# A change to a kernel

A Trainium2 kernel in raw Bass. Each change is traced through the code before it is run; then its result is given, and at the end why.

## The inputs

From the reference program:

~~~python
kernel_name = 'mk_adj_resnorm_d4_adj_512_6e130a'
~~~

The reference program's inputs, by name, type and shape:

~~~text
x: float32 [128, 64, 512]
adj: int32 [64, 64]
L0_gnn_W: float32 [512, 1024]
L0_gnn_b: float32 [512]
L1_gnn_W_heads: float32 [4, 512, 512]
L1_gnn_a_heads: float32 [4, 1024]
L1_gnn_W_out: float32 [2048, 512]
L1_gnn_a_out: float32 [1024]
L1_gnn_w1: float32 [512, 512]
L1_gnn_b1: float32 [512]
L1_gnn_w2: float32 [512, 512]
L1_gnn_b2: float32 [512]
L1_gnn_ln_gamma: float32 [512]
L1_gnn_ln_beta: float32 [512]
L2_gnn_W: float32 [512, 512]
L2_gnn_a_src: float32 [512]
L2_gnn_a_dst: float32 [512]
L3_gnn_W: float32 [512, 512]
L3_gnn_a_src: float32 [512]
L3_gnn_a_dst: float32 [512]
~~~

## The kernel

This version passes the check below. Parts that the changes do not touch are left out, as marked.

~~~python
from contextlib import ExitStack
import concourse.bass as bass
from concourse import mybir
F32 = mybir.dt.float32
F32R = mybir.dt.float32r
I32 = mybir.dt.int32
ALU = mybir.AluOpType
ACT = mybir.ActivationFunctionType
AX_X = mybir.AxisListType.X
P = 128
D = 512
KC = D // P
NODES = 64
HEADS = 4
# ... lines 15 to 19 left out
def ge(eng, sem, value):
    if not isinstance(value, int) or value > 0:
        eng.wait_ge(sem, value)
def capped(n, most):
    return min(n, most) if isinstance(n, int) else n
def split_passes(hi_lhs, lo_lhs, hi_rhs, lo_rhs):
    return ((hi_lhs, hi_rhs), (hi_lhs, lo_rhs), (lo_lhs, hi_rhs))
def product(nc, out, lhs, rhs, chunks, first=True, last=True):
    n = len(chunks)
    for c, (kl, kr) in enumerate(chunks):
        passes = split_passes(lhs[0][:, kl, :], lhs[1][:, kl, :], rhs[0][:, kr, :], rhs[1][:, kr, :])
        for q, (a, b) in enumerate(passes):
            ins = nc.tensor.matmul(out, a, b, start=first and c == 0 and q == 0,
                                   stop=last and c == n - 1 and q == 2)
    return ins
class Attention:
    def __init__(self, nc, mem, ctx, name, heads, slope, scores_psum, turned_psum, mask=None, f_parts=1):
        def sb(n, shape, dt=F32):
            return mem.enter_context(nc.sbuf_tensor(f"{name}_{n}", shape, dt))
        def sem(n):
            return ctx.enter_context(nc.semaphore(f"{name}_{n}"))
        self.heads, self.slope, self.mask = heads, slope, mask
        self.f_parts = f_parts
# ... lines 43 to 49 stand in the diff
        self.peak = sb("peak", [P, heads])
        self.total = sb("total", [P, heads])
        self.inv = sb("inv", [P, heads])
        self.prob = sb("prob", [P, heads, 2, NODES])
# ... lines 54 to 59 stand in the diff
        self.prob_ready, self.turned_done, self.turned_ready = (
# ... lines 61 to 78 stand in the diff
        dve.wait_ge(self.f_ready, self.f_parts * (t + 1))
        ge(dve, self.exp_ready, t)
        nc.vector.tensor_tensor(self.e1[:], self.scores_psum.rearrange("p (h j) -> p h j", h=self.heads),
                                self.f[:, self.heads:, None].to_broadcast(shape), ALU.add
                                ).then_inc(self.summed, 1)
        dve.wait_ge(self.summed, t + 1)
        nc.vector.scalar_tensor_tensor(self.e2[:], self.e1[:], self.slope, self.e1[:], ALU.mult, ALU.max
                                       ).then_inc(self.leaky, 1)
        dve.wait_ge(self.leaky, t + 1)
        nc.vector.memset(self.pause[:], 0.0)
        nc.vector.copy_predicated(self.e2[:], self.mask[:, None, :].to_broadcast(shape),
                                  fill[:, 0:1, None].to_broadcast(shape)).then_inc(self.masked, 1)
        dve.wait_ge(self.masked, t + 1)
        nc.vector.tensor_reduce(self.peak[:], self.e2[:], AX_X, ALU.max, negate=True
                                ).then_inc(self.peaked, 1)
    def act_exp(self, nc, act, t):
        ge(act, self.prob_ready, t)
        act.wait_ge(self.peaked, t + 1)
        ge(act, self.inverted, t)
        nc.scalar.activation(self.ex[:, 0, :], self.e2[:, 0, :], ACT.Exp, bias=self.peak[:],
                             accum_out=self.total[:]).then_inc(self.exp_ready, 1)
    def dve_after_exp(self, nc, dve, t):
        dve.wait_ge(self.exp_ready, t + 1)
        ge(dve, self.prob_ready, t)
        nc.vector.reciprocal(self.inv[:], self.total[:]).then_inc(self.inverted, 1)
    def pool_prob(self, nc, pool, t):
# ... lines 105 to 107 left out
        for g in range(2):
            ins = nc.gpsimd.tensor_tensor(self.prob[:, :, g, :], self.ex[:],
                                          self.inv[:, :, None].to_broadcast([P, self.heads, NODES]), ALU.mult)
        ins.then_inc(self.prob_ready, 1)
    def pe_turn(self, nc, pe, t, ident):
        pe.wait_ge(self.prob_ready, t + 1)
        ge(pe, self.turned_ready, 2 * t)
        for h in range(self.heads):
            ins = nc.tensor.transpose(self.turned_psum[:, h, :],
                                      self.prob[:, h, :, :].rearrange("p g j -> p (g j)"), ident[:])
        ins.then_inc(self.turned_done, 1)
    def act_turned(self, nc, act, t):
        act.wait_ge(self.turned_done, t + 1)
        if isinstance(t, int) and t == 0:
            act.wait_ge(self.zeroed, 1)
        for g in range(2):
            r = slice(g * NODES, (g + 1) * NODES)
            nc.scalar.copy(self.turned[r, :, r], self.turned_psum[r, :, r]).then_inc(self.turned_ready, 1)
class HeadAttention:
    def __init__(self, nc, mem, ctx, name, kept, diag, ones, mask):
        def sb(n, shape, dt=F32):
            return mem.enter_context(nc.sbuf_tensor(f"{name}_{n}", shape, dt))
        def sem(n):
            return ctx.enter_context(nc.semaphore(f"{name}_{n}"))
        self.mask = mask
        self.scores_psum = self.turned_psum = self.prob = None
        self.shape = [P, HEADS, NODES]
        self.f = sb("f", [P, 2, 2 * HEADS])
        self.diag, self.ones = diag[:], ones
        self.e1, self.ex = kept[:, 2], kept[:, 3]
        self.f_halves = sb("f_halves", [P, 2 * HEADS], F32R)
        self.peak = sb("peak", [P, HEADS])
        self.total = sb("total", [P, HEADS])
        self.inv = sb("inv", [P, HEADS])
# ... lines 142 to 148 stand in the diff
        self.totalled, self.inverted, self.prob_ready = sem("totalled"), sem("inverted"), sem("prob_ready")
        self.turned_done, self.turned_ready = sem("turned_done"), sem("turned_ready")
    def pool_diag(self, nc, pool, t, p, j, i64):
        pool.wait_ge(self.f_ready[j], 8 * p + HEADS)
# ... lines 153 to 163 stand in the diff
                                ALU.mult).then_inc(self.diag_ready, 1)
    def pe_scores(self, nc, pe, t, same_graph):
        pe.wait_ge(self.diag_ready, t + 1)
        ge(pe, self.summed, t)
        for half in range(2):
            ins = nc.tensor.matmul(self.scores_psum, same_graph[:].bitcast(F32R),
                                   self.diag[:, half * HEADS:(half + 1) * HEADS, :].rearrange("p h j -> p (h j)"),
                                   start=half == 0, stop=half == 1)
        ins.then_inc(self.scores_done, 1)
    def dve_before_exp(self, nc, dve, t, p, j, fill):
        dve.wait_ge(self.scores_done, t + 1)
        dve.wait_ge(self.f_ready[j], 8 * p + 2 * HEADS)
        ge(dve, self.exp_ready, t)
        nc.vector.tensor_tensor(self.e1, self.scores_psum.rearrange("p (h j) -> p h j", h=HEADS),
                                self.f[:, j, HEADS:, None].to_broadcast(self.shape), ALU.add
                                ).then_inc(self.summed, 1)
        dve.wait_ge(self.summed, t + 1)
        nc.vector.scalar_tensor_tensor(self.e1, self.e1, SLOPE_L1, self.e1, ALU.mult, ALU.max
                                       ).then_inc(self.leaky, 1)
        dve.wait_ge(self.leaky, t + 1)
        nc.vector.memset(self.pause[:], 0.0)
        nc.vector.copy_predicated(self.e1, self.mask[:, None, :].to_broadcast(self.shape),
                                  fill[:, 0:1, None].to_broadcast(self.shape)).then_inc(self.masked, 1)
# ... lines 187 to 189 left out
        nc.vector.tensor_tensor(self.e1, self.e1, self.peak[:, :, None].to_broadcast(self.shape),
                                ALU.subtract).then_inc(self.shifted, 1)
# ... lines 192 to 202 left out
    def pool_prob(self, nc, pool, t):
        pool.wait_ge(self.inverted, t + 1)
        ge(pool, self.turned_done, t)
        for g in range(2):
            ins = nc.gpsimd.tensor_tensor(self.prob[:, :, g, :], self.ex,
                                          self.inv[:, :, None].to_broadcast(self.shape), ALU.mult)
        ins.then_inc(self.prob_ready, 1)
    def pe_turn(self, nc, pe, t, ident):
        pe.wait_ge(self.prob_ready, t + 1)
        ge(pe, self.turned_ready, 2 * t)
        for h in range(HEADS):
            ins = nc.tensor.transpose(self.turned_psum[:, h, :],
                                      self.prob[:, h, :, :].rearrange("p g j -> p (g j)"), ident[:])
        ins.then_inc(self.turned_done, 1)
    def act_turned(self, nc, act, t, p, j, agg_done):
        act.wait_ge(self.turned_done, t + 1)
        ge(act, agg_done, 4 * (p - 1) + 2 + j + 1)
        for g in range(2):
            r = slice(g * NODES, (g + 1) * NODES)
            nc.scalar.copy(self.turned[r, j, :, :], self.turned_psum[r, :, r]).then_inc(self.turned_ready, 1)
class Norm:
    def __init__(self, nc, ctx, name, shifted=False):
        def sb(n, shape):
            return ctx.enter_context(nc.sbuf_tensor(f"{name}_{n}", shape, F32))
        def sem(n):
            return ctx.enter_context(nc.semaphore(f"{name}_{n}"))
# ... lines 229 to 246 left out
    def pool_rstd(self, nc, pool, t, used, consts):
# ... lines 248 to 250 left out
        if self.shifted:
            nc.gpsimd.tensor_tensor(self.less[:], self.mv[:, 0:1], consts[:, 2:3], ALU.mult
# ... lines 253 to 257 left out
        if self.shifted:
            pool.wait_ge(self.rstd_ready, t + 1)
            pool.wait_ge(self.less_ready, t + 1)
            nc.gpsimd.tensor_tensor(self.shift[:], self.less[:], self.rstd[:], ALU.mult
                                    ).then_inc(self.shift_ready, 1)
class SlotAttention:
    def __init__(self, nc, ctx, name, slot, cols, scores_psum, turned_psum):
        def sem(n):
            return ctx.enter_context(nc.semaphore(f"{name}_{n}"))
        def piece(at, width):
            return slot[:, at:at + width].rearrange("p (h n) -> p h n", h=1)
        self.scores_psum, self.turned_psum = scores_psum, turned_psum
        self.diag, self.e1, self.e2, self.ex = (piece(k * NODES, NODES) for k in range(4))
        self.prob = slot[:, 4 * NODES:6 * NODES].rearrange("p (h g n) -> p h g n", h=1, g=2)
        self.turned = piece(6 * NODES, P)
        self.f, self.peak, self.total, self.inv = cols[:, 0:2], cols[:, 8:9], cols[:, 16:17], cols[:, 24:25]
        self.zeroed, self.f_ready, self.diag_ready = sem("zeroed"), sem("f_ready"), sem("diag_ready")
        self.scores_done, self.summed, self.leaky = sem("scores_done"), sem("summed"), sem("leaky")
# ... lines 276 to 291 left out
    def act_turned(self, nc, act, t):
# ... lines 293 to 295 left out
        for g in range(2):
            r = slice(g * NODES, (g + 1) * NODES)
            nc.scalar.copy(self.turned[r, :, r], self.turned_psum[r, :, r]).then_inc(self.turned_ready, 1)
class SlotNorm:
    def __init__(self, nc, ctx, name, cols, shifted=False):
        def sem(n):
            return ctx.enter_context(nc.semaphore(f"{name}_{n}"))
# ... lines 303 to 318 left out
    def pool_rstd(self, nc, pool, t, used, consts):
        pool.wait_ge(self.mv_ready, t + 1)
        nc.gpsimd.tensor_tensor(self.veps, self.mv[:, 1:2], consts[:, 0:1], ALU.add).then_inc(self.veps_ready, 1)
        if self.shifted:
            nc.gpsimd.tensor_tensor(self.less, self.mv[:, 0:1], consts[:, 2:3], ALU.mult
# ... lines 324 to 327 left out
        if self.shifted:
            pool.wait_ge(self.rstd_ready, t + 1)
            pool.wait_ge(self.less_ready, t + 1)
            nc.gpsimd.tensor_tensor(self.shift, self.less, self.rstd, ALU.mult).then_inc(self.shift_ready, 1)
def gnn_stack_kernel(nc, x, x_turned, adj, W0T, b0, Wh, ah, Wo, ao, w1, b1, w2, b2, gamma, beta,
                     W2, a2s, a2d, W3, a3s, a3d, out):
    B, N, _ = x.shape
# ... lines 335 to 345 left out
    with ExitStack() as top:
        def sb(n, shape, dt=F32):
            return top.enter_context(nc.sbuf_tensor(n, shape, dt))
        def sem(n):
            return top.enter_context(nc.semaphore(n))
# ... lines 351 to 353 left out
        ones = sb("ones", [P, P])
        VB = (HEADS + 2) * KC
        v_cols = sb("v_cols", [P, VB, 2])
        same_graph = sb("same_graph", [P, P])
        i64 = sb("i64", [P, NODES])
        norm_consts = sb("norm_consts", [P, 3])
        fill1 = sb("fill1", [P, 1])
        mask1 = sb("mask1", [P, NODES], I32)
        bias23 = sb("bias23", [P, NODES])
# ... lines 363 to 366 left out
        diag_halves = sb("ah_diag", [P, 2 * HEADS, NODES], F32R)
        sb("above_diag", [P, 2 * HEADS * NODES])
# ... lines 369 to 373 left out
        at = HeadAttention(nc, top, top, "ah", kept, diag_halves, ones, mask1)
# ... lines 375 to 381 left out
        with ExitStack() as ctx:
            def sb(n, shape, dt=F32):
                return ctx.enter_context(nc.sbuf_tensor(n, shape, dt))
            def sem(n):
                return ctx.enter_context(nc.semaphore(n))
# ... lines 387 to 402 left out
            adj_i = sb("adj_i", [P, NODES], I32)
            adj_bd, zero_f, adj_f = z[:, 0:P], z[:, P:P + NODES], z[:, P + NODES:2 * P]
# ... lines 405 to 408 left out
            wj_psum = ctx.enter_context(nc.psum_tensor("wj_psum", [P, D], F32))
            wi_psum = [ctx.enter_context(nc.psum_tensor(f"wi_psum{b}", [P, D], F32)) for b in range(2)]
            nb_psum = [ctx.enter_context(nc.psum_tensor(f"nb_psum{b}", [P, D], F32)) for b in range(2)]
            junk = ctx.enter_context(nc.psum_tensor("junk0", [P, D], F32))
            early_turn = ctx.enter_context(nc.psum_tensor("early_turn", [P, KC, P], F32))
# ... lines 414 to 417 left out
            at.scores_psum = early_scores[:, 0:HEADS * NODES]
# ... lines 419 to 460 left out
            def _(sp):
                sp.dma_start(xf[0][:], turned_rows(0)).then_inc(turned_loaded[0], 16)
                for g in range(2):
                    sp.dma_start(adj_i[g * NODES:(g + 1) * NODES, :], adj).then_inc(small_loaded, 16)
# ... lines 465 to 475 left out
                def step(t, r, q, G):
                    late = isinstance(G, int) and G >= HEADS
                    if q is not None and r == 0:
                        ge(sp, v_part, 2 * q)
                        for k in range(2):
                            a = ((a2d, a2s), (a3d, a3s))[G - HEADS][k] if late else ah[
                                bass.ds(G, 1), k * D:(k + 1) * D].rearrange("a o -> (a o)")
                            sp.dma_start(a_pair[:, k, :], a.partition_broadcast(P)).then_inc(pair_loaded, 16)
                    if q is not None and r % 2 == 0:
                        ge(sp, v_part, 2 * q)
                        source = (W2, W3)[G - HEADS][q % KC * P:(q % KC + 1) * P, :] if late else rows(Wh_rows, q)
# ... lines 487 to 502 left out
            def _(pool):
                nc.gpsimd.memset(ident[:], 0.0).then_inc(zeros_set, 1)
                nc.gpsimd.memset(i64[:], 0.0).then_inc(zeros_set, 1)
                nc.gpsimd.memset(adj_bd, 0.0).then_inc(zeros_set, 1)
                nc.gpsimd.memset(same_graph[:], 0.0).then_inc(zeros_set, 1)
# ... lines 508 to 510 left out
                nc.gpsimd.memset(ones[:], 1.0).then_inc(consts_set, 1)
                pool.wait_ge(zeros_set, 4)
                for g in range(2):
                    r = slice(g * NODES, (g + 1) * NODES)
                    pool.wait_ge(zeros_set, 4 + g)
                    nc.gpsimd.memset(same_graph[r, r], 1.0).then_inc(consts_set, 1)
                    pool.wait_ge(consts_set, 6 + g)
                    nc.gpsimd.affine_select(out=i64[:], in_=i64[:], compare_op=ALU.not_equal, fill=1.0,
                                            base=-g * NODES, pattern=[[-1, NODES]], channel_multiplier=1
# ... lines 520 to 532 left out
                def split_lo(q):
                    pool.wait_ge(big_hi_ready, q + 1)
                    nc.gpsimd.tensor_tensor(big_lo[:, bass.ds(q, 1), :], stage[:, None, :],
                                            big_hi[:, bass.ds(q, 1), :].bitcast(F32), ALU.subtract
# ... lines 537 to 541 left out
                def early(t):
                    if t == 52:
                        at.pool_diag(nc, pool, 0, 0, 0, i64)
                    if t == 54:
                        at.pool_diag(nc, pool, 1, 0, 1, i64)
# ... lines 547 to 629 left out
            def _(dve):
# ... lines 631 to 636 left out
                nc.vector.tensor_scalar(bias23[:], adj_f, 0.0, MASKED_L23, ALU.is_equal, ALU.mult
                                        ).then_inc(setup_step, 1)
                nc.vector.tensor_scalar(zero_f, adj_f, 0.0, None, ALU.is_equal).then_inc(setup_step, 1)
                for g in range(2):
                    r = slice(g * NODES, (g + 1) * NODES)
# ... lines 642 to 645 left out
                nc.vector.tensor_scalar(gate[:], none[:], -1.0, 1.0, ALU.mult, ALU.add).then_inc(setup_step, 1)
                dve.wait_ge(bd_turned, 1)
                nc.vector.tensor_copy(adj_T[:], nb_psum[1][:, 0:P]).then_inc(adj_T_ready, 1)
                def x_lo(t, b):
                    dve.wait_ge(xT_hi_ready, t + 1)
                    nc.vector.tensor_tensor(xT[b][1][:], xf[b][:], xT[b][0][:].bitcast(F32), ALU.subtract
                                            ).then_inc(xT_lo_ready, 1)
                for k in range(2 * KC // WP):
                    first = (k * WP + KC) % (2 * KC)
                    dve.wait_ge(w0_hi_ready, k + 1)
                    nc.vector.tensor_tensor(w0[1][:, first:first + WP, :], w0f[k],
                                            w0[0][:, first:first + WP, :].bitcast(F32),
                                            ALU.subtract).then_inc(w0_lo_ready, 1)
                    if k == 0:
                        x_lo(0, 0)
                    if k == 1:
                        dve.wait_ge(b0_loaded, 16)
                        nc.vector.tensor_scalar(db[:], db[:], deg[:], None, ALU.mult).then_inc(setup_step, 1)
                def keep_f(i):
# ... lines 665 to 668 left out
                    for half in range(2):
                        nc.vector.tensor_copy(at.f[:, j, (1 - half) * HEADS:(2 - half) * HEADS],
                                              early_f[:, half * HEADS:(half + 1) * HEADS]
# ... lines 672 to 683 left out
                def step(t, r, q, G):
# ... lines 685 to 689 left out
                    nc.vector.tensor_tensor(wj[1][:], wj_psum[:], wj[0][:].bitcast(F32), ALU.subtract
                                            ).then_inc(wj_lo_ready, 1)
                    if q is not None:
# ... lines 693 to 697 left out
                        nc.vector.tensor_tensor_reduce(
                            out=junk[:], in0=v_stage[:], in1=a_pair[:, b, :], scale=1.0, scalar=0.0,
                            op0=ALU.mult, op1=ALU.add,
# ... lines 701 to 709 left out
                    nc.vector.scalar_tensor_tensor(z[:], wi_psum[b][:], deg[:], xb[:], ALU.mult, ALU.add
# ... lines 711 to 721 left out
            def _(pe):
                def products(t, r):
# ... lines 724 to 727 left out
                    for part in range(2):
# ... lines 729 to 731 left out
                        ins = product(nc, wj_psum[:], xT[b], w0, chunks, first=part == 0, last=part == 1)
                    ins.then_inc(wj_done, 1)
                    ge(pe, own_ready, t - 1)
                    for part in range(2):
# ... lines 736 to 738 left out
                        ins = product(nc, wi_psum[b][:], xT[b], w0, chunks, first=part == 0, last=part == 1)
                    ins.then_inc(wi_done, 1)
# ... lines 741 to 753 left out
                def turn_early(i):
# ... lines 755 to 757 left out
                    for c in range(KC):
                        ins = nc.tensor.transpose(early_turn[:, c, :], early_x[:, c * P:(c + 1) * P], ident[:])
                    ins.then_inc(early_turned, 1)
                def dots_early(i):
                    pe.wait_ge(early_kept, i + 1)
                    for c in range(KC):
                        ins = nc.tensor.matmul(early_f.rearrange("p (k h) -> p k h", k=2), early_xT[:, c, :],
                                               v_cols[:, 0:HEADS * KC, :].rearrange("p (h c) k -> p c k h", c=KC)[:, c],
                                               start=c == 0, stop=c == KC - 1)
                    ins.then_inc(early_f_done, 1)
                for t in range(T - 16, T):
# ... lines 769 to 772 left out
                    if t == 54:
                        at.pe_scores(nc, pe, 0, same_graph)
                    if t == 56:
                        at.pe_scores(nc, pe, 1, same_graph)
# ... lines 777 to 781 left out
        with ExitStack() as ctx:
            early = ExitStack()
            def sb(n, shape, dt=F32):
                return early.enter_context(nc.sbuf_tensor(n, shape, dt))
            def sem(n):
                return ctx.enter_context(nc.semaphore(n))
            def pb(n, shape):
                return ctx.enter_context(nc.psum_tensor(n, shape, F32))
# ... lines 790 to 812 left out
            SO, SH, ST = NODES, P, 3 * P
            at.prob = sb("ah_prob", [P, HEADS, 2, NODES])
            at.scores_psum = smallp[:, SH:SH + HEADS * NODES]
            at.turned_psum = shared[:].rearrange("p (h n) -> p h n", h=HEADS)
            ao_ = Attention(nc, early, ctx, "ao", 1, SLOPE_L1, smallp[:, SO:SO + NODES],
# ... lines 818 to 830 left out
                sem("cols_loaded"), sem("att_hi_made"), sem("att_lo_made"), sem("att_b2_made"),
# ... lines 832 to 836 left out
            def late(n, shape, dt=F32):
                return ctx.enter_context(nc.sbuf_tensor(n, shape, dt))
            w_hi = late("w_hi", [P, 4 * KC, D], F32R)
            attS = [(late("att_hi0", [P, KC, 2 * P], F32R), late("att_lo0", [P, KC, 2 * P], F32R))]
            stage = [w_first, late("w_second", [P, KC, D])]
            h1, still_first = late("h1", [P, D]), late("still_first", [P, D])
            h1T_hi0, g3_terms = late("h1T_hi0", [P, KC, 2 * P], F32R), late("g3_terms", [P, 2, D])
            h1T = [(h1T_hi0, late("h1T_lo0", [P, KC, 2 * P], F32R))]
            w_lo = late("w_lo", [P, 4 * KC, D], F32R)
            att = [late(f"att{b}", [P, D]) for b in range(2)]
            x1 = [late(f"x1r{b}", [P, D]) for b in range(2)]
            x1b, y, z1 = late("x1b", [P, D]), late("y", [P, D]), late("z1", [P, D])
            x2 = [late(f"x2_{r}", [P, D]) for r in range(R)]
            cols = late("cols", [P, D])
            x3 = [late(f"x3_{r}", [P, D]) for r in range(R)]
            res, gamma_row, beta_row = late("res", [P, D]), late("gamma_row", [P, D]), late("beta_row", [P, D])
            h1T.append((late("h1T_hi1", [P, KC, 2 * P], F32R), late("h1T_lo1", [P, KC, 2 * P], F32R)))
            g2_agg = (late("g2_agg_hi", [P, KC, P], F32R), late("g2_agg_lo", [P, KC, P], F32R))
            g3_rows = late("g3_v_row", [P, 2, D])
            attS.append((late("att_hi1", [P, KC, 2 * P], F32R), late("att_lo1", [P, KC, 2 * P], F32R)))
            g3_agg = (late("g3_agg_hi", [P, KC, P], F32R), late("g3_agg_lo", [P, KC, P], F32R))
            g3_z = late("g3_z", [P, D])
            still_layer1 = late("still_layer1", [P, TAIL])
            g2_rows, g2_terms, g2_z = late("g2_v_row", [P, 2, D]), late("g2_terms", [P, 2, D]), late("g2_z", [P, D])
            diag_v = [late(f"diag_v{k}", [P, KC, P]) for k in range(2)]
            g2_own, g3_own = late("g2_own", [P, D]), late("g3_own", [P, D])
            still_out, b1_col = late("still_out", [P, 552]), late("b1_col", [P, KC])
            bank_b = hp[0]
            agg_2, agg_3 = (bank.rearrange("p (c n) -> p c n", c=KC) for bank in (agg[:, 0, :], shared[:]))
            small_2, small_3 = agg[:, 1, :], smallp[:]
            n_y = SlotNorm(nc, ctx, "ny", cols[:, 0:64])
            n_1 = SlotNorm(nc, ctx, "n1", cols[:, 64:128], shifted=True)
            class Gat:
                def __init__(self, name, q, agg, small, sums, own, at, rows, terms, aggS, z):
                    self.q, self.agg, self.sums = q, agg, sums
                    self.att = SlotAttention(nc, ctx, name, own, cols[:, at:at + 64], small[:, 0:NODES],
                                             small[:, NODES:NODES + P].rearrange("p (h n) -> p h n", h=1))
                    self.norm = SlotNorm(nc, ctx, name + "_n", cols[:, at + 64:at + 128], shifted=True)
                    self.v_row, self.terms, self.aggS, self.z = rows, terms, aggS, z
                    self.agg_done, self.agg_hi_ready, self.agg_lo_ready = (
                        sem(name + "_agg_done"), sem(name + "_agg_hi_ready"), sem(name + "_agg_lo_ready"))
                    self.sums_done, self.z_ready, self.x_ready = (
                        sem(name + "_sums_done"), sem(name + "_z_ready"), sem(name + "_x_ready"))
                    self.diag_v_ready, self.v_spread, self.v_ready, self.terms_ready = (
                        sem(name + "_diag_v_ready"), sem(name + "_v_spread"), sem(name + "_v_ready"),
                        sem(name + "_terms_ready"))
            g2 = Gat("g2", 2 * KC, agg_2, small_2, wop[0], g2_own, 128, g2_rows, g2_terms, g2_agg, g2_z)
            g3 = Gat("g3", 3 * KC, agg_3, small_3, wop[1], g3_own, 256, g3_rows, g3_terms, g3_agg, g3_z)
            g2.wide, g3.wide = wop, (wop[1], shared)
            weights = (w1, w2, W2, W3)
            w_loaded = [sem(f"w_loaded{b}") for b in range(2)]
            w_hi_parts, w_lo_parts, rows_loaded = sem("w_hi_parts"), sem("w_lo_parts"), sem("rows_loaded")
            att_loaded = [sem(f"att_loaded{b}") for b in range(2)]
# ... lines 890 to 935 left out
            def _(sp):
# ... lines 937 to 944 left out
                sp.dma_start(b1_col[:], b1.rearrange("(c p) -> p c", p=P), allow_slow_non_contiguous=True).then_inc(cols_loaded, 16)
# ... lines 946 to 1051 left out
            def _(pool):
                nc.gpsimd.sem_clear(layer0_sems)
                ao_.pool_zero(nc)
                def products_of(t, p, j, ks):
                    for k in ks:
# ... lines 1057 to 1064 left out
                        nc.gpsimd.tensor_tensor(terms[:, k % TR, :], xd[:], v_row[:, k, :], ALU.mult
                                                ).then_inc(terms_ready, 1)
                def split_att(s, j):
                    pool.wait_ge(att_hi_made, s + 1)
                    nc.gpsimd.tensor_tensor(who[j][:].bitcast(F32R), attT[:], att_hi[:].bitcast(F32), ALU.subtract
                                            ).then_inc(att_lo_made, 1)
                    if isinstance(s, int) and s == 0:
                        pool.wait_ge(cols_loaded, 32)
                    pool.wait_ge(att_lo_made, s + 1)
                    nc.gpsimd.tensor_tensor(attT[:].rearrange("p (c n) -> p c n", c=KC),
                                            attT[:].rearrange("p (c n) -> p c n", c=KC),
                                            b2_col[:, :, None].to_broadcast([P, KC, P]), ALU.add
                                            ).then_inc(att_b2_made, 1)
                def step(p):
                    m = p - 1
                    if pair(p + 1):
                        if later(p):
                            products_of(2 * p + 3, p + 1, 1, range(2, 4))
                        at.pool_prob(nc, pool, 2 * p + 2)
                        if later(p):
                            products_of(2 * p + 3, p + 1, 1, range(4, 5))
                    if pair(p - 2):
                        split_att(2 * (p - 2) + 1, 1)
                    if pair(p + 1):
                        if later(p):
                            products_of(2 * p + 3, p + 1, 1, range(5, 6))
                        at.pool_diag(nc, pool, 2 * p + 3, p + 1, 1, i64)
# ... lines 1092 to 1098 stand in the diff
                    if fresh(p + 2):
                        products_of(2 * p + 4, p + 2, 0, range(0, 2))
                    if pair(m):
                        ao_.pool_prob(nc, pool, 2 * m)
                    if pair(p + 1):
                        at.pool_prob(nc, pool, 2 * p + 3)
# ... lines 1105 to 1111 stand in the diff
                        at.pool_diag(nc, pool, 2 * p + 4, p + 2, 0, i64)
                    if pair(m):
                        ao_.pool_prob(nc, pool, 2 * m + 1)
                    if fresh(p + 2):
                        products_of(2 * p + 4, p + 2, 0, range(6, NV))
                    if pair(m):
                        split_att(2 * m, 0)
                    if pair(p + 2):
                        products_of(2 * p + 5, p + 2, 1, range(0, 2))
                at.pool_diag(nc, pool, 2, 1, 0, i64)
                run(pool, step, first=0)
                def products3(g, t, k, x, ready):
                    if isinstance(t, int) and t == 0:
                        pool.wait_ge(g.v_ready, 2)
                    pool.wait_ge(ready, t + 1)
                    ge(pool, g.att.f_ready, 2 * t + k - 1)
                    nc.gpsimd.tensor_tensor(g.terms[:, k, :], x, g.v_row[:, k, :], ALU.mult
                                            ).then_inc(g.terms_ready, 1)
                def diag3(g, t):
                    pool.wait_ge(g.att.f_ready, 2 * t + 1)
                    ge(pool, g.att.scores_done, t)
                    nc.gpsimd.tensor_tensor(g.att.diag[:, 0, :], i64[:],
                                            g.att.f[:, 0:1].to_broadcast([P, NODES]), ALU.mult
# ... lines 1135 to 1142 left out
                    if live(n, 1):
                        n_y.pool_rstd(nc, pool, n - 1, z1_ready, norm_consts)
                    if live(n, 6):
                        g3.norm.pool_rstd(nc, pool, n - 6, g3.x_ready, norm_consts)
                    if live(n, 1):
                        n_1.pool_rstd(nc, pool, n - 1, x2_ready, norm_consts)
                    if live(n, 0):
                        shift_x1(n, r)
                    if live(n, 3):
                        g2.norm.pool_rstd(nc, pool, n - 3, g2.x_ready, norm_consts)
                    if live(n, 1):
                        for k in range(2):
                            products3(g2, n - 1, k, x2[(r - 1) % R][:], x2_ready)
                        diag3(g2, n - 1)
                    if live(n, 3):
                        for k in range(2):
                            products3(g3, n - 3, k, x3[(r - 3) % R][:], g2.x_ready)
                    if isinstance(n, int) and n == 2:
                        split_att(T - 1, 1)
                m = PAIRS - 1
                split_att(2 * m - 1, 1)
                g2.att.pool_zero(nc)
# ... lines 1165 to 1173 stand in the diff
                n_y.pool_rstd(nc, pool, 0, z1_ready, norm_consts)
                n_1.pool_rstd(nc, pool, 0, x2_ready, norm_consts)
                for k in range(2):
                    products3(g2, 0, k, x2[0][:], x2_ready)
                diag3(g2, 0)
                shift_x1(1, 1)
                split_att(2 * m, 0)
                pool.wait_ge(wo_done, 8 * PAIRS)
                run3(pool, step3)
            @block.scalar
            def _(act):
                def dots(t, p, j, ks):
                    for k in ks:
                        if k == 0:
                            ge(act, at.diag_ready, t - 1)
                        if k == HEADS:
                            ge(act, at.summed, t - 1)
                        act.wait_ge(terms_ready, NV * (t - EARLY) + k + 1)
                        nc.scalar.activation(terms[:, k % TR, :], terms[:, k % TR, :], ACT.Identity,
                                             accum_out=at.f[:, j, k:k + 1]).then_inc(at.f_ready[j], 1)
                def y_hi(p, q, j, side):
                    act.wait_ge(agg_done, 4 * p + 2 * q + j + 1)
# ... lines 1196 to 1201 left out
                def exp(k, half):
                    act.wait_ge(h_done, 2 * k + half + 1)
                    ge(act, hT_lo_ready, 2 * (k - 1) + half + 1)
                    nc.scalar.activation(ex[half][:], hp[half][:], ACT.Exp).then_inc(ex_ready, 1)
                def h_hi(k, half):
                    act.wait_ge(hv_ready, 2 * k + half + 1)
                    ge(act, wo_done, 2 * (k - 1) + half + 1)
                    nc.scalar.copy(hT[0][:, 2 * half:2 * half + 2, :].rearrange("p c n -> p (c n)"), ex[half][:]
# ... lines 1210 to 1377 left out
                def prob3(g, t):
                    act.wait_ge(g.att.gated, t + 1)
                    ge(act, g.att.turned_done, t)
                    nc.scalar.activation(g.att.prob[:, 0, :, :],
                                         g.att.ex[:, 0, None, :].to_broadcast([P, 2, NODES]),
                                         ACT.Identity, scale=g.att.inv[:]).then_inc(g.att.prob_ready, 1)
                def h1_relu(i, r, bank=hp[1]):
# ... lines 1385 to 1387 left out
                    for c in range(2):
                        own = slice(c * 2 * P, (c + 1) * 2 * P)
                        ins = nc.scalar.activation(h1[:, own], bank[:, own], ACT.Relu,
                                                   bias=b1_col[:, first + c:first + c + 1])
                    ins.then_inc(h1_ready, 1)
# ... lines 1393 to 1493 left out
            def _(dve):
                def diagonals_v(ks):
                    for k in ks:
                        h, half = k % HEADS, 1 - k // HEADS
                        ge(dve, v_spread, k - 1)
                        nc.vector.tensor_tensor(who[k % 2][:].rearrange("p (c n) -> p c n", c=KC),
                                                ident[:, None, :].to_broadcast([P, KC, P]),
                                                v_cols[:, h * KC:(h + 1) * KC, half:half + 1]
                                                .to_broadcast([P, KC, P]), ALU.mult).then_inc(v_diag_ready, 1)
                def y_lo(p, q, j, side):
                    dve.wait_ge(y_hi_ready, 2 * (4 * p + 2 * q + j) + side + 1)
                    own = slice(j * P, (j + 1) * P)
                    nc.vector.tensor_tensor(
# ... lines 1507 to 1509 left out
                        ALU.subtract).then_inc(y_lo_ready, 1)
                def elu(k, half):
                    dve.wait_ge(ex_ready, 2 * k + half + 1)
                    nc.vector.tensor_scalar(ex[half][:], ex[half][:], 1.0, -1.0, ALU.min, ALU.add
                                            ).then_inc(neg_ready, 1)
                    dve.wait_ge(neg_ready, 2 * k + half + 1)
                    nc.vector.tensor_tensor(ex[half][:], hp[half][:], ex[half][:], ALU.max
                                            ).then_inc(hv_ready, 1)
                def h_lo(k, half):
                    dve.wait_ge(hT_hi_ready, 2 * k + half + 1)
                    own = slice(2 * half, 2 * half + 2)
                    nc.vector.tensor_tensor(hT[1][:, own, :].rearrange("p c n -> p (c n)"), ex[half][:],
                                            hT[0][:, own, :].bitcast(F32).rearrange("p c n -> p (c n)"),
                                            ALU.subtract).then_inc(hT_lo_ready, 1)
                def out_f(s, j, junk=junk, fresh_junk=False):
# ... lines 1525 to 1533 left out
                    nc.vector.tensor_tensor_reduce(
                        out=junk, in0=who[j][:], in1=ao_row[:, 0, :], scale=1.0, scalar=0.0,
                        op0=ALU.mult, op1=ALU.add, accum_out=ao_.f[:, 1:2]).then_inc(fo_part, 1)
                    dve.wait_ge(fo_part, s + 1)
                    nc.vector.tensor_tensor_reduce(
                        out=junk, in0=who[j][:], in1=ao_row[:, 1, :], scale=1.0, scalar=0.0,
                        op0=ALU.mult, op1=ALU.add, accum_out=ao_.f[:, 0:1]).then_inc(ao_.f_ready, 1)
# ... lines 1541 to 1642 left out
                def weights_lo(k):
                    for c in range(KC):
                        dve.wait_ge(w_hi_parts, k * KC + c + 1)
                        nc.vector.tensor_tensor(w_lo[:, k * KC + c, :], stage[k % 2][:, c, :],
                                                w_hi[:, k * KC + c, :].bitcast(F32), ALU.subtract
                                                ).then_inc(w_lo_parts, 1)
                def diagonals(g, k):
                    for s in range(2):
                        first = (HEADS + k - 2) * KC
                        nc.vector.tensor_tensor(diag_v[s][:], ident[:, None, :].to_broadcast([P, KC, P]),
                                                v_cols[:, first:first + KC, s:s + 1].to_broadcast([P, KC, P]),
                                                ALU.mult).then_inc(g.diag_v_ready, 1)
                def agg_lo(g, t):
                    dve.wait_ge(g.agg_hi_ready, t + 1)
                    nc.vector.tensor_tensor(g.aggS[1][:], g.agg[:], g.aggS[0][:].bitcast(F32), ALU.subtract
                                            ).then_inc(g.agg_lo_ready, 1)
                def scores(g, t):
                    a = g.att
                    dve.wait_ge(a.scores_done, t + 1)
                    dve.wait_ge(a.f_ready, 2 * t + 2)
                    nc.vector.scalar_tensor_tensor(a.e1[:, 0, :], a.scores_psum, a.f[:, 1:2], bias23[:],
                                                   ALU.add, ALU.add).then_inc(a.summed, 1)
                def leaky(g, t):
# ... lines 1666 to 1668 left out
                    nc.vector.scalar_tensor_tensor(a.e2[:], a.e1[:], SLOPE_L23, a.e1[:], ALU.mult, ALU.max
# ... lines 1670 to 1683 left out
                def after_exp(g, t):
# ... lines 1685 to 1689 left out
                    nc.vector.tensor_scalar(a.inv[:], a.inv[:], gate[:], None, ALU.mult).then_inc(a.gated, 1)
                def h1_lo(i, r):
                    _, own, b = halves(i, r)
                    dve.wait_ge(h1T_hi_ready, i + 1)
                    nc.vector.tensor_tensor(h1T[b][1][:, own, :].rearrange("p c n -> p (c n)"), h1[:],
                                            h1T[b][0][:, own, :].bitcast(F32).rearrange("p c n -> p (c n)"),
                                            ALU.subtract).then_inc(h1T_lo_ready, 1)
                def first_norm(t, r):
# ... lines 1698 to 1705 left out
                    nc.vector.scalar_tensor_tensor(y[:], y[:], n_y.mv[:, 0:1], gamma_row[:],
                                                   ALU.subtract, ALU.mult).then_inc(scaled, 1)
                def second_norm(t):
# ... lines 1709 to 1712 left out
                    nc.vector.scalar_tensor_tensor(z1[:], y[:], n_y.rstd, x1b[:], ALU.mult, ALU.add).then_inc(z1_ready, 1)
# ... lines 1714 to 1792 left out
            def _(pe):
                def aggregate(p, q, j):
# ... lines 1795 to 1797 left out
                    for c in range(KC):
                        for g in range(2):
                            own = slice(g * NODES, (g + 1) * NODES)
                            ins = nc.tensor.matmul(by_head(agg[:, g, :])[:, :, c, :],
                                                   xa[j][own, c * P:(c + 1) * P],
                                                   at.turned[own, j, 2 * q:2 * q + 2, :], start=True, stop=True)
                    ins.then_inc(agg_done, 1)
                def project(p, h):
# ... lines 1806 to 1808 left out
                    for half in range(2):
                        ge(pe, hv_ready, 2 * (k - 1) + half + 1)
                        for s in range(2):
                            f = slice((2 * half + s) * P, (2 * half + s + 1) * P)
                            for c in range(KC):
                                passes = split_passes(big_hi[:, h * KC + c, f], big_lo[:, h * KC + c, f],
                                                      yT[0][:, side, c, :], yT[1][:, side, c, :])
                                for i, (a, b) in enumerate(passes):
                                    ins = nc.tensor.matmul(hp[half][:, s * 2 * P:(s + 1) * 2 * P], a, b,
                                                           start=c == 0 and i == 0, stop=c == KC - 1 and i == 2)
                        ins.then_inc(h_done, 1)
                def out_part(m, h, c):
                    k = 4 * m + h
                    pe.wait_ge(hT_lo_ready, 2 * k + c // 2 + 1)
                    for j in range(2):
# ... lines 1824 to 1828 left out
                        for i, (a, b) in enumerate(passes):
                            ins = nc.tensor.matmul(wop[j][:], a, b, start=h == 0 and c == 0 and i == 0,
                                                   stop=h == HEADS - 1 and c == KC - 1 and i == 2)
                    if c % 2 == 1:
                        ins.then_inc(wo_done, 1)
                def out_sums(s, j):
                    pe.wait_ge(ao_.turned_ready, 2 * s + 2)
                    for c in range(KC):
                        ins = nc.tensor.matmul(shared[:, c * P:(c + 1) * P], who[j][:, c * P:(c + 1) * P],
                                               ao_.turned[:, 0, :], start=True, stop=True)
                    ins.then_inc(uo_done, 1)
                def spread_v(ks):
                    for k in ks:
                        pe.wait_ge(v_diag_ready, k + 1)
                        ge(pe, v_ready, k - 1)
                        nc.tensor.matmul(wop[k % 2][:], ones[:], who[k % 2][:], start=True, stop=True
                                         ).then_inc(v_spread, 1)
                def step(p):
# ... lines 1847 to 1873 left out
                    if pair(m):
                        ge(pe, at.summed, capped(2 * p + 3, T))
                        ao_.pe_scores(nc, pe, 2 * m, same_graph)
# ... lines 1877 to 1880 left out
                    if pair(p + 1):
                        ge(pe, ao_.summed, 2 * m + 1)
                        at.pe_scores(nc, pe, 2 * p + 3, same_graph)
# ... lines 1884 to 1895 left out
                    if pair(m):
                        pe.wait_ge(ao_.turned_ready, 2 * (2 * m + 1))
                        ao_.pe_scores(nc, pe, 2 * m + 1, same_graph)
# ... lines 1899 to 1921 left out
                    if pair(p + 2):
                        ge(pe, ao_.turned_ready, 2 * (2 * m + 2))
                        at.pe_scores(nc, pe, 2 * p + 4, same_graph)
# ... lines 1925 to 1928 left out
                at.pe_scores(nc, pe, 2, same_graph)
                spread_v([2])
                run(pe, step, first=0)
                def aggregate3(g, t, x):
                    pe.wait_ge(g.att.turned_ready, 2 * t + 2)
                    ge(pe, g.agg_lo_ready, t)
                    for c in range(KC):
                        ins = nc.tensor.matmul(g.agg[:, c, :], x[:, c * P:(c + 1) * P], g.att.turned[:, 0, :],
                                               start=True, stop=True)
                    ins.then_inc(g.agg_done, 1)
                def project3(g, t, part):
# ... lines 1940 to 1945 left out
                    ins = product(nc, g.sums[:], g.aggS, (w_hi, w_lo),
                                  [(c, g.q + c) for c in range(2 * part, 2 * part + 2)],
                                  first=part == 0, last=part == 1)
                    if part == 1:
                        ins.then_inc(g.sums_done, 1)
                def spread(g, t):
                    pe.wait_ge(g.att.diag_ready, t + 1)
                    ge(pe, g.att.turned_ready, 2 * t)
                    nc.tensor.matmul(g.att.scores_psum, same_graph[:], g.att.diag[:, 0, :],
                                     start=True, stop=True).then_inc(g.att.scores_done, 1)
                def first_half(i, r, bank=hp[1]):
# ... lines 1957 to 1959 left out
                    for s in range(2):
                        f = slice((first + s) * P, (first + s + 1) * P)
                        for c in range(KC):
                            passes = split_passes(w_hi[:, c, f], w_lo[:, c, f],
                                                  attS[b][0][:, c, :], attS[b][1][:, c, :])
                            for q, (x, y) in enumerate(passes):
                                ins = nc.tensor.matmul(bank[:, s * 2 * P:(s + 1) * 2 * P], x, y,
                                                       start=c == 0 and q == 0, stop=c == KC - 1 and q == 2)
                    ins.then_inc(h1_done, 1)
                def second_product(n, r, part):
# ... lines 1970 to 1974 left out
                    ins = product(nc, bank_b[:], [half[:, :, own] for half in h1T[b]], (w_hi, w_lo),
                                  [(c, KC + c) for c in range(2 * part, 2 * part + 2)],
                                  first=part == 0, last=part == 1)
                    if part == 1:
                        ins.then_inc(y_done, 1)
# ... lines 1980 to 1983 left out
                def spread_rows(g):
                    for s in range(2):
                        pe.wait_ge(g.diag_v_ready, s + 1)
                        nc.tensor.matmul(g.wide[s][:], ones[:], diag_v[s][:].rearrange("p c n -> p (c n)"),
# ... lines 1988 to 2039 left out
                ao_.pe_scores(nc, pe, 2 * m, same_graph)
# ... lines 2041 to 2046 left out
                ao_.pe_scores(nc, pe, 2 * m + 1, same_graph)
# ... lines 2048 to 2063 left out
def kernel(**inputs):
# ... lines 2065 to 2070 left out
    for name in _INS:
# ... lines 2072 to 2076 left out
        args.append(nc.dram_tensor(f"in_{name}", a.shape, _mybir.dt.from_np(a.dtype), kind="ExternalInput").ap())
        if name == 'x':
            n_rows, width = a.size // a.shape[-1], a.shape[-1]
# ... lines 2080 to 2082 left out
            args.append(nc.dram_tensor("in_x_turned", turned.shape, _mybir.dt.from_np(turned.dtype),
                                       kind="ExternalInput").ap())
    shape = inputs['x'].shape
    out = nc.dram_tensor("out_0", shape, _mybir.dt.float32, kind="ExternalOutput").ap()
# ... lines 2087 to 2089 left out
~~~

## The check

Each version is built for the chip and then run in the instruction-level simulator with its race detector on. The run must end, and the outputs must be finite and agree with the reference within bounds. A version can fail by a data race, a semaphore race, a deadlock, NaN or inf, wrong values, a read of memory that it has not written, or a refusal by the build. The simulator fills memory that was never written with NaN and refuses most reads of bytes that still belong to an earlier tile.

## Change 1, to the kernel above

~~~diff
--- before.py
+++ after.py
@@ -43,7 +43,8 @@
         self.scores_psum = scores_psum
         self.turned_psum = turned_psum
         self.f = sb("f", [P, 2 * heads])
-        self.diag = sb("diag", [P, heads, NODES])
+        self.f_halves = sb("f_halves", [P, 2], F32R)
+        self.diag = sb("diag", [P, 2, NODES], F32R)
         self.e1 = sb("e1", [P, heads, NODES])
         self.e2 = sb("e2", [P, heads, NODES])
         self.ex = sb("ex", [P, heads, NODES])
@@ -54,6 +55,7 @@
         self.turned = sb("turned", [P, heads, P])
         self.pause = sb("pause", [P, 1])
         self.zeroed = sem("zeroed")
+        self.f_made = sem("f_made")
         self.f_ready, self.diag_ready, self.scores_done = sem("f_ready"), sem("diag_ready"), sem("scores_done")
         self.summed, self.leaky, self.masked = sem("summed"), sem("leaky"), sem("masked")
         self.peaked, self.exp_ready, self.inverted = sem("peaked"), sem("exp_ready"), sem("inverted")
@@ -61,18 +63,25 @@
             sem("prob_ready"), sem("turned_done"), sem("turned_ready"))
     def pool_zero(self, nc):
         nc.gpsimd.memset(self.turned[:], 0.0).then_inc(self.zeroed, 1)
-    def pool_diag(self, nc, pool, t, i64):
+    def pool_diag(self, nc, pool, t, i64, ones):
         pool.wait_ge(self.f_ready, self.f_parts * t + (self.f_parts + 1) // 2)
         ge(pool, self.scores_done, t)
-        shape = [P, self.heads, NODES]
+        hi, lo = self.f_halves[:, 0:1], self.f_halves[:, 1:2]
+        nc.gpsimd.tensor_tensor(hi, self.f[:, 0:1], ones[:, 0:1], ALU.mult).then_inc(self.f_made, 1)
+        pool.wait_ge(self.f_made, 2 * t + 1)
+        nc.gpsimd.tensor_tensor(lo, self.f[:, 0:1], hi.bitcast(F32), ALU.subtract).then_inc(self.f_made, 1)
+        pool.wait_ge(self.f_made, 2 * t + 2)
+        shape = [P, 2, NODES]
         nc.gpsimd.tensor_tensor(self.diag[:], i64[:, None, :].to_broadcast(shape),
-                                self.f[:, 0:self.heads, None].to_broadcast(shape),
+                                self.f_halves[:, :, None].bitcast(F32).to_broadcast(shape),
                                 ALU.mult).then_inc(self.diag_ready, 1)
     def pe_scores(self, nc, pe, t, same_graph):
         pe.wait_ge(self.diag_ready, t + 1)
         ge(pe, self.summed, t)
-        nc.tensor.matmul(self.scores_psum, same_graph[:], self.diag[:].rearrange("p h j -> p (h j)"),
-                         start=True, stop=True).then_inc(self.scores_done, 1)
+        for half in range(2):
+            ins = nc.tensor.matmul(self.scores_psum, same_graph[:].bitcast(F32R), self.diag[:, half, :],
+                                   start=half == 0, stop=half == 1)
+        ins.then_inc(self.scores_done, 1)
     def dve_before_exp(self, nc, dve, t, fill):
         shape = [P, self.heads, NODES]
         dve.wait_ge(self.scores_done, t + 1)
@@ -142,7 +151,7 @@
         self.turned = sb("turned", [P, 2, HEADS, NODES])
         self.pause = sb("pause", [P, 1])
         self.f_ready = [sem("f_ready0"), sem("f_ready1")]
-        self.f_hi_made, self.f_lo_made = sem("f_hi_made"), sem("f_lo_made")
+        self.f_made = sem("f_made")
         self.diag_ready, self.scores_done = sem("diag_ready"), sem("scores_done")
         self.summed, self.leaky, self.masked = sem("summed"), sem("leaky"), sem("masked")
         self.peaked, self.shifted, self.exp_ready = sem("peaked"), sem("shifted"), sem("exp_ready")
@@ -153,11 +162,11 @@
         ge(pool, self.scores_done, t)
         hi, lo = self.f_halves[:, 0:HEADS], self.f_halves[:, HEADS:2 * HEADS]
         nc.gpsimd.tensor_tensor(hi, self.f[:, j, 0:HEADS], self.ones[:, 0:HEADS], ALU.mult
-                                ).then_inc(self.f_hi_made, 1)
-        pool.wait_ge(self.f_hi_made, t + 1)
+                                ).then_inc(self.f_made, 1)
+        pool.wait_ge(self.f_made, 2 * t + 1)
         nc.gpsimd.tensor_tensor(lo, self.f[:, j, 0:HEADS], hi.bitcast(F32), ALU.subtract
-                                ).then_inc(self.f_lo_made, 1)
-        pool.wait_ge(self.f_lo_made, t + 1)
+                                ).then_inc(self.f_made, 1)
+        pool.wait_ge(self.f_made, 2 * t + 2)
         shape = [P, 2 * HEADS, NODES]
         nc.gpsimd.tensor_tensor(self.diag, i64[:, None, :].to_broadcast(shape),
                                 self.f_halves[:, :, None].bitcast(F32).to_broadcast(shape),
@@ -1092,7 +1101,7 @@
                         if later(p):
                             products_of(2 * p + 3, p + 1, 1, range(6, 7))
                     if pair(m):
-                        ao_.pool_diag(nc, pool, 2 * m, i64)
+                        ao_.pool_diag(nc, pool, 2 * m, i64, ones)
                     if pair(p + 1):
                         if later(p):
                             products_of(2 * p + 3, p + 1, 1, range(7, NV))
@@ -1105,7 +1114,7 @@
                     if fresh(p + 2):
                         products_of(2 * p + 4, p + 2, 0, range(2, 3))
                     if pair(m):
-                        ao_.pool_diag(nc, pool, 2 * m + 1, i64)
+                        ao_.pool_diag(nc, pool, 2 * m + 1, i64, ones)
                     if fresh(p + 2):
                         products_of(2 * p + 4, p + 2, 0, range(3, 6))
                     if pair(p + 2):
@@ -1165,9 +1174,9 @@
                 pool.wait_ge(h_done, 8 * PAIRS)
                 pool.wait_ge(at.turned_done, T)
                 g3.att.pool_zero(nc)
-                ao_.pool_diag(nc, pool, 2 * m, i64)
+                ao_.pool_diag(nc, pool, 2 * m, i64, ones)
                 ao_.pool_prob(nc, pool, 2 * m)
-                ao_.pool_diag(nc, pool, 2 * m + 1, i64)
+                ao_.pool_diag(nc, pool, 2 * m + 1, i64, ones)
                 pool.wait_ge(rows_loaded, 32)
                 shift_x1(0, 0)
                 ao_.pool_prob(nc, pool, 2 * m + 1)
~~~

### Trace

1. The diff by hunk.
 - `Attention.__init__`: new `f_halves` [P, 2] F32R. `diag` goes from [P, 1, 64] F32 to [P, 2, 64] F32R. New semaphore `f_made`.
 - `Attention.pool_diag`: gains `ones`, two split instructions and two waits, and a two-half product.
 - `Attention.pe_scores`: two F32R matmuls into `scores_psum`.
 - `HeadAttention`: `f_hi_made` and `f_lo_made` merge into `f_made`, with waits 2t+1 and 2t+2.
 - Four call sites pass `ones`.

2. Merged semaphore in `HeadAttention`. At t=0, hi brings `f_made` to 1 and the wait is 1; lo brings it to 2 and the wait is 2. At t=1 the values are 3 and 4. At t=T-1 they are 2T-1 and 2T. Only Pool increments it, and each increment is awaited before the next is issued. No wait can be met by the other increment, so this closes.

3. `ao_` split: who writes the sources? `self.f[:, 0:1]` is written by the second `tensor_tensor_reduce` in `out_f`, which increments `ao_.f_ready`. The wait `self.f_parts * t + (self.f_parts + 1) // 2` is t+1 for one part. `ones` is filled in the first block by `memset(ones[:], 1.0)`. `lo` reads `hi` after `f_made` reaches 2t+1, and the product reads both after 2t+2.

4. Can hi of step t+1 overwrite `f_halves` while the product of t still reads it? `ge(pool, self.scores_done, t)` at t+1 demands t+1 scores. Those follow `pe.wait_ge(self.diag_ready, t + 1)`, so the product is complete. The same chain covers `diag` against the PE read: the increment sits on the second matmul, and the Trainium skill's TensorE page says matmuls complete in program order.

5. Legality and values. All new Pool operands are in SBUF. The matmul takes F32R on both sides, with `same_graph` bitcast as in `HeadAttention`, and the output is 64 columns in one bank. The first matmul has start and the second accumulates with nothing between them on PE, so the written bits of those columns are set for the second. hi is the rounded f and lo is the remainder, so their sum recovers f closely. Values close if the memory is intact.

6. Memory placement. `ao_` is built with `mem` = `early`, right after `at.prob`. The `late` tensors are laid over the `early` ones, and names such as `still_first`, `still_layer1` and `still_out` are placeholders with no other printed use. What does `still_out`, [P, 552], hold clear? Old `ao_` size in fp32 columns, each tensor padded to 32 bytes (8 columns):
 - f: 8.
 - diag, e1, e2, ex: 4·64 = 256.
 - peak, total, inv: 24.
 - prob: 128.
 - turned: 128.
 - pause: 8.
 The total is 8+256+24+128+128+8 = 552, exactly the constant. `still_out` is therefore the hole over `ao_`, and it ends where the old `ao_` ended.

7. New `ao_` size: f_halves adds 8 and diag adds 64, giving 624 columns. `still_out` remains 552. The start does not move, because the growth is inside `ao_` and the late tensors before `still_out` keep their widths. Offsets inside the new `ao_`:
 - f 0–8, f_halves 8–16, diag 16–144.
 - e1 144–208, e2 208–272, ex 272–336.
 - peak, total and inv 336–360.
 - prob 360–488, turned 488–616, pause 616–624.

8. What follows the hole? `still_out, b1_col = late("still_out", [P, 552]), late("b1_col", [P, KC])`. `b1_col` has 4 columns and lands at offsets 552–556. Before the change that was just past `ao_`; now it is inside `ao_.turned`, at columns 552-488 = 64 to 67.

9. Is `b1_col` live while `ao_` is? The load stands near the head of the second SP block: `sp.dma_start(b1_col[:], ...).then_inc(cols_loaded, 16)`. Pool's `split_att` waits `pool.wait_ge(cols_loaded, 32)` at s == 0, so the load belongs to layer 1's start. `ao_.pool_zero(nc)` is near the head of the Pool block and writes all of `turned`, with only `sem_clear` before it. No printed wait orders the DMA and that memset, and neither queue holds for the other. They touch the same bytes on 128 partitions: two unordered writes.

10. Later consequences. `act_turned` copies into `self.turned[r, :, r]`; for g=1, r is 64:128, which includes columns 64–67 of the lower half of the partitions. ACT waits `turned_done` and, at t=0, `zeroed`, not `cols_loaded`. Rows 0–63 of those columns ought to stay zero for the block-diagonal product in `out_sums`, but hold b1 if the DMA lands last. `h1_relu` would then read `b1_col` bytes overwritten by ACT. So values are also wrong, after the race.

11. Could left-out lines place `ao_` elsewhere? The exact base address rests on lines that are left out, 790–812 among them. The 552 match to the column, and a bias loaded while the layer-1 tensors live, both fit one placement: `b1_col` immediately past `ao_`. The total growth of 288 bytes is not by itself a space refusal that can be shown.

12. Weighing. The semaphores, the F32R split and the accumulation hold. The enlarged `ao_` outgrows its fixed hole by 72 columns, and the bias load shares bytes with `ao_.turned`. The overlap is met at the opening of the second block, before any output is compared, so a data race is the forecast, with wrong values behind it.

Verdict before the run: it fails with a data race (chance of passing: 6 in 100).

### Result

The version failed with a data race.

~~~text
RaceCondition: Single-core race (core 0)
WRITE(b1_col) without proper synchronization with prior op WRITE(ao_turned) which is Pool instruction #446, but this WRITE is only synchronized with Pool instructions through #445. The current op is SDMA packets on HWDGE queue of SP (qSPDynamicHW) engines 0,1,2,3,4,5,6,7,8,9,10,11,12,13,14,15 (#180 on engine 0).
Prior Instruction I-3932 :  PL Memset out=[dt.float32@ao_turned_set:[[128, 128], [1, 128]]] mode=Const constant=0  update:S[ao_zeroed]++1
Current Instruction I-3417 :  SP DMACopy out=[dt.float32@b1_col_set:[[4, 128], [1, 4], [1, 1]]] in=[dt.float32@in_L1_gnn_b1_set:[[1, 128], [128, 4], [1, 1]]] queue=qSPDynamicHW mode=Copy oob_is_err=True cce_op=AluOpType.bypass single_packet=False ant_dge_precooked=True  update:S[cols_loaded]+=16
~~~

## Trying a fix

Step 8 found it: the message's SP load into `b1_col` and Pool's Memset of `ao_turned` (#446, awaited only through #445) are that overlap. The hole `still_out` must grow from 552 to step 7's 624, so `b1_col` again lies past `ao_`; a wait would not save the bias.

~~~diff
--- before.py
+++ after.py
@@ -870,5 +870,5 @@
             diag_v = [late(f"diag_v{k}", [P, KC, P]) for k in range(2)]
             g2_own, g3_own = late("g2_own", [P, D]), late("g3_own", [P, D])
-            still_out, b1_col = late("still_out", [P, 552]), late("b1_col", [P, KC])
+            still_out, b1_col = late("still_out", [P, 624]), late("b1_col", [P, KC])
             bank_b = hp[0]
             agg_2, agg_3 = (bank.rearrange("p (c n) -> p c n", c=KC) for bank in (agg[:, 0, :], shared[:]))
~~~

The hole becomes 552 + 72 = 624 columns, so `b1_col` should start where `ao_.pause` ends and share no byte with `ao_`. The risk is space: the late tensors end 288 bytes higher per partition, though `ao_` already reached column 624 without a refusal. A tensor left out of the print may also follow in either stack. The split and its semaphores trace clean, so a pass is likely. Chance of passing: 85 in 100.

The patched version passed the check.

The run confirms the wider hole: the race is gone and no second fault showed, though the patched version was not run on a chip. This cures the fault, since the two writes now have separate bytes and no wait was added. It keeps the whole change and gives up 288 bytes per partition. That `b1_col` starts exactly where `ao_.pause` ends rests on left-out lines, and the pass does not prove it.

## Why change 1 failed

Tensors that are live together may share no byte that both need at the same time, and nothing ties a placeholder's constant to the tensors it stands for. The rule comes from the code's overlay of `late` on `early`, with the constant counted by hand.

Before the change that constant equalled the padded size of `ao_`, so `b1_col` began past it and the bias load needed no order against `ao_.pool_zero(nc)`.

A chip would be harmed too: even with the load last, b1 would sit in columns where the block-diagonal `turned` needs zeros (not run).

The trace in hindsight. Steps 6 to 9 decided it, by counting the hole against the old and the new `ao_` and placing the bias load against `ao_.pool_zero(nc)`. The result settles step 11's doubt about the overlap, though not the exact base address. Step 9 spoke of printed waits only; the message confirms that no wait in the left-out lines orders the load after the memset. Step 6's padding to 8 columns was assumed, not printed; the exact match at 552 supports it, while the pass at 624 only agrees with it, since a smaller `ao_` would pass there too. Step 10's wrong values behind the race were not seen, since the run stopped at the race; the patched version removes the overlap that they would come from.

To carry over. When a change enlarges tensors in a region that later tensors overlay by a hand-counted placeholder, recount the placeholder with padding and find which live tensor the next allocation would fall into.
